# A change to a kernel

A Trainium2 kernel in raw Bass. Each change is traced through the code before it is run; then its result is given, and at the end why.

## The inputs

From the reference program:

~~~python
kernel_name = 'mk_xattn_ffn_d1_seqx_r8_0d5e2b'
~~~

The reference program's inputs, by name, type and shape:

~~~text
x: float32 [4, 256, 256]
ctx_512: float32 [4, 256, 64]
L0_xattn_W_k: float32 [64, 64]
L0_xattn_b_k: float32 [64]
L0_xattn_ln_gamma: float32 [256]
L0_xattn_ln_beta: float32 [256]
L0_ffn_router_w: float32 [32, 256]
L0_ffn_router_b: float32 [32]
L0_ffn_gate_w: float32 [32, 192, 256]
L0_ffn_up_w: float32 [32, 192, 256]
L0_ffn_down_w: float32 [32, 256, 192]
L0_ffn_shared_gate_w: float32 [192, 256]
L0_ffn_shared_up_w: float32 [192, 256]
L0_ffn_shared_down_w: float32 [256, 192]
~~~

## The kernel

This version passes the check below.

~~~python
from contextlib import ExitStack
import concourse.bass as bass
from concourse import mybir
F32 = mybir.dt.float32
BF16 = mybir.dt.bfloat16
I32 = mybir.dt.int32
U32 = mybir.dt.uint32
ALU = mybir.AluOpType
ACT = mybir.ActivationFunctionType
AX = mybir.AxisListType
P = 128
B, S, H = 4, 256, 256
D = 64
NE, TOPK, I = 32, 4, 192
ROUTED_SCALE = 1.8
T = B * S
NT = T // P
TB = S // P
HALF = NT // 2
RSQRT_BITS = 0x5F3759DF
HC = H // P
GU = 2 * I
ROUTES = T * TOPK
PAIRS = NE // 2
HALF_ROWS = 64
SPILL_PAIRS = 15
OFTEN = 4
SPILL_SLOTS = 64
TILES = NE + SPILL_SLOTS // 2
SLOTS = 8
RING = 8
LEAD = 3
GROUP = 4
SHARED = NE
LATE = 20
I0, I1 = 128, 64
LN_EPS, SIM_EPS = 1e-5, 1e-6
SIM_SCALE = float(H) ** -0.5
def build(nc, x, ctxT, wkT, bk, gamma, beta, routerT, router_b, w_gu, w_da, w_db, out):
    es = ExitStack()
    with es:
        def sb(name, shape, dt=F32):
            return es.enter_context(nc.sbuf_tensor(name, shape, dt))
        def pb(name):
            return es.enter_context(nc.psum_tensor(name, [P, 512], F32))
        def sem(name):
            return es.enter_context(nc.semaphore(name))
        rows_d = nc.dram_tensor("rows_d", [T, H], F32, kind="Internal").ap()
        y_d = nc.dram_tensor("y_d", [ROUTES + TILES * P, H], F32, kind="Internal").ap()
        wgu = sb("wgu", [P, (NE + 1) * HC * GU])
        wda = sb("wda", [P, (NE + 1) * H])
        wdb = sb("wdb", [P, PAIRS + 1, H])
        SCRATCH = (NE - LATE) * HC * GU
        at = [0]
        def scratch(parts, words, dt=F32):
            a = wgu[0:parts, LATE * HC * GU + at[0]:LATE * HC * GU + at[0] + words]
            at[0] += words
            assert at[0] <= SCRATCH
            return a if dt == F32 else a.bitcast(dt)
        ctxT_s = scratch(D + 1, T)
        wkT_s = scratch(D + 1, D)
        kvT = scratch(D, T)
        kv = scratch(P, NT * D)
        outT = scratch(D, T)
        gam = scratch(P, S)
        bet = scratch(P, S)
        z1 = scratch(P, 2 * S).rearrange("p (b s) -> p b s", b=2)
        z2 = scratch(P, NT * S).rearrange("p (k s) -> p k s", k=NT)
        logits = scratch(P, NT * NE).rearrange("p (k e) -> p k e", k=NT)
        stats = scratch(P, NT * 6).rearrange("p (k s) -> p k s", k=NT)
        mv_s = scratch(P, NT * 2).rearrange("p (k s) -> p k s", k=NT)
        rs_s = scratch(P, NT)
        newton = scratch(P, 3 * HALF).rearrange("p (v k) -> p v k", v=3)
        at[0] = 0
        NC = NT * TOPK
        oh = scratch(P, NC * NE // 2, BF16)
        prod = scratch(P, NC * NE)
        eqj = scratch(P, NC * TILES // 2, BF16)
        lists = scratch(P, NC * 2 * TILES // 2, BF16)
        eqr = scratch(P, NC * P // 2, BF16)
        cum = scratch(P, (NT + 1) * NE).rearrange("p (k e) -> p k e", k=NT + 1)
        slot = scratch(P, NT * NE).rearrange("p (k e) -> p k e", k=NT)
        slot_a = scratch(P, NT * NE).rearrange("p (k e) -> p k e", k=NT)
        slot_b = scratch(P, NT * NE).rearrange("p (k e) -> p k e", k=NT)
        over_i = scratch(P, NE, I32)
        over_f = scratch(P, NE)
        pre = scratch(P, 2 * (16 + NE)).rearrange("p (b e) -> p b e", b=2)
        jump = scratch(P, NE)
        place = scratch(P, NC)
        place_i = scratch(P, 3 * NC, I32).rearrange("p (v n) -> p v n", v=3)
        place_f = scratch(P, 2 * NC).rearrange("p (v n) -> p v n", v=2)
        idx_pk = scratch(P, 2 * TILES).rearrange("p (v j) -> p v j", v=2)
        idx_a = scratch(P, TILES)
        idx_b = scratch(P, TILES)
        slot_e = scratch(P, SPILL_SLOTS)
        oh4 = oh.rearrange("p (k c e) -> p k c e", k=NT, c=TOPK)
        hits = prod.bitcast(BF16).rearrange("p (s e) -> p s e", s=SPILL_SLOTS)
        prod4 = prod.rearrange("p (k c e) -> p k c e", k=NT, c=TOPK)
        prod3 = prod.rearrange("p (n e) -> p n e", n=NC)
        eqj3 = eqj.rearrange("p (n j) -> p n j", n=NC)
        lists4 = lists.rearrange("p (n v j) -> p n v j", n=NC, v=2)
        eqr3 = eqr.rearrange("p (n r) -> p n r", n=NC)
        xres = sb("xres", [P, NT, H])
        xn = sb("xn", [P, NT, H])
        xnT = sb("xnT", [P, HC, T])
        rt_w = sb("rt_w", [P, HC, NE])
        rt_b = sb("rt_b", [1, NE])
        ones_row = sb("ones_row", [1, P])
        ident = sb("ident", [P, P])
        lower = sb("lower", [P, P], BF16)
        ones = sb("ones", [P, P], BF16)
        iota_f = sb("iota_f", [P, P])
        iota_b = sb("iota_b", [P, P], BF16)
        pcol = sb("pcol", [P, 1])
        dummy = sb("dummy_row", [P, TILES])
        tile_no = sb("tile_no", [P, NT, TOPK], BF16)
        mv = sb("mv", [P, NT, 2])
        rs = sb("rs", [P, NT])
        nmax = sb("nmax", [P, NT])
        esum = sb("esum", [P, NT])
        rsum = sb("rsum", [P, NT])
        top = sb("top", [P, NT, 8])
        topi = sb("topi", [P, NT, 8], U32)
        w4 = sb("w4", [P, NT, TOPK])
        wsum = sb("wsum", [P, NT])
        idxf = sb("idxf", [P, NT, TOPK])
        idx = sb("idx", [P, TILES + 2 * LEAD], I32)
        to = sb("to", [P, TILES], I32)
        from_k = sb("from_k", [P, TILES], I32)
        slot_ei = sb("slot_ei", [P, SPILL_SLOTS], I32)
        spills = sb("spills", [P, 1], I32)
        xg = [xn[:, u, :] for u in range(RING)]
        xgT = sb("xgT", [P, 2, HC, P])
        sg = sb("sg", [P, 2, I])
        h = sb("h", [P, 2 * I])
        hT = sb("hT", [P, 4 * P])
        y = sb("y", [P, 4, H])
        landing = wgu[:, 0:NC * H].rearrange("p (k c h) -> p k c h", k=NT, c=TOPK)
        ps_x = [pb(f"ps_x{n}") for n in range(2)]
        ps_g = [pb(f"ps_g{n}") for n in range(2)]
        ps_h = [pb(f"ps_h{n}") for n in range(2)]
        ps_y = [pb(f"ps_y{n}") for n in range(2)]
        x_in = [sem(f"x_in{n}") for n in range(2)]
        ctx_in, affine_in, router_in = sem("ctx_in"), sem("affine_in"), sem("router_in")
        w_shared = sem("w_shared")
        w_group = [sem(f"w_group{n}") for n in range(LATE // GROUP)]
        w_pair = [sem(f"w_pair{n}") for n in range((NE - LATE) // 2)]
        w_slot = [sem(f"w_slot{n}") for n in range(SLOTS)]
        dve_const, pool_const = sem("dve_const"), sem("pool_const")
        xn_ready = sem("xn_ready")
        xT_done, xT_copied = sem("xT_done"), sem("xT_copied")
        kvT_done, kv_done, kv_copied = sem("kvT_done"), sem("kv_done"), sem("kv_copied")
        oT_done, oT_copied = sem("oT_done"), sem("oT_copied")
        sim_done, sim_read, z_ready, exp_done = sem("sim_done"), sem("sim_read"), sem("z_ready"), sem("exp_done")
        x2_ready, logit_done, logit_copied = sem("x2_ready"), sem("logit_done"), sem("logit_copied")
        top_ready, wexp_done, rows_in = sem("top_ready"), sem("wexp_done"), sem("rows_in")
        oh_ready, rank_done = sem("oh_ready"), sem("rank_done")
        eqj_ready, tile_part, places_ready, idx_done = sem("eqj_ready"), sem("tile_part"), sem("places_ready"), sem("idx_done")
        idx_ready, spill_ready = sem("idx_ready"), sem("spill_ready")
        dve_step, pool_step = sem("dve_step"), sem("pool_step")
        s_gu, s_silu, s_mul, s_hT, s_hTc, s_dn, s_sum = (
            sem(n) for n in ("s_gu", "s_silu", "s_mul", "s_hT", "s_hTc", "s_dn", "s_sum"))
        r_xT, r_xTc, r_gu, r_silu, r_mul, r_hT, r_hTc, r_dn, r_y = (
            sem(n) for n in ("r_xT", "r_xTc", "r_gu", "r_silu", "r_mul", "r_hT", "r_hTc", "r_dn", "r_y"))
        gathered = [sem(f"gathered{n}") for n in range(RING)]
        scattered = [sem(f"scattered{n}") for n in range(4)]
        y_in, final, out_done = [sem(f"y_in{n}") for n in range(NT)], sem("final"), sem("out_done")
        def w_up(e, c):
            return wgu[:, (e * HC + c) * GU:(e * HC + c + 1) * GU]
        def w_up_all(e):
            return wgu[:, e * HC * GU:(e + 1) * HC * GU]
        def w_down0(e):
            return wda[:, e * H:(e + 1) * H]
        def w_down1(e):
            at = e % 2 * I1
            return wdb[at:at + I1, e // 2, :]
        def spill_down1(s, n):
            at = s % 2 * I1
            return wdb[at:at + I1, 2 * (s % SLOTS) + n, :]
        shared_h = [h[:, n * I:(n + 1) * I] for n in range(2)]
        shared_hT0 = [hT[:, 2 * n * P:(2 * n + 1) * P] for n in range(2)]
        shared_hT1 = [hT[0:I1, (2 * n + 1) * P:(2 * n + 2) * P] for n in range(2)]
        h_first = [h[:, 0:I0], h[:, I0:2 * I0]]
        h_rest = [h[:, 2 * I0:2 * I0 + I1], h[:, 2 * I0 + I1:2 * I]]
        hT_first = [hT[:, 0:P], hT[:, P:2 * P]]
        hT_rest = [hT[0:I1, 2 * P:3 * P], hT[I1:2 * I1, 2 * P:3 * P]]
        block = es.enter_context(nc.Block())
        @block.sync
        def _(sp):
            xv = x.rearrange("(k p) h -> p k h", p=P)
            sp.dma_start(xres[:, 0:4, :], xv[:, 0:4, :]).then_inc(x_in[0], 16)
            sp.dma_start(ctxT_s[0:D, :], ctxT).then_inc(ctx_in, 16)
            sp.dma_start(wkT_s[0:D, :], wkT).then_inc(ctx_in, 16)
            sp.dma_start(wkT_s[D:D + 1, :], bk).then_inc(ctx_in, 16)
            sp.dma_start(xres[:, 4:8, :], xv[:, 4:8, :]).then_inc(x_in[1], 16)
            sp.dma_start(gam, gamma.to_broadcast([P, S])).then_inc(affine_in, 16)
            sp.dma_start(bet, beta.to_broadcast([P, S])).then_inc(affine_in, 16)
            sp.dma_start(rt_w[:, :, :], routerT).then_inc(router_in, 16)
            sp.dma_start(rt_b[:, :], router_b).then_inc(router_in, 16)
            by_pair = w_db[:, 0:NE * H].rearrange("i (m t h) -> i m t h", t=2, h=H)
            def load_group(g):
                a, b, done = g * GROUP, (g + 1) * GROUP, w_group[g]
                sp.dma_start(wgu[:, a * HC * GU:b * HC * GU], w_gu[:, a * HC * GU:b * HC * GU]).then_inc(done, 16)
                sp.dma_start(wda[:, a * H:b * H], w_da[:, a * H:b * H]).then_inc(done, 16)
                for t in range(2):
                    sp.dma_start(wdb[t * I1:(t + 1) * I1, a // 2:b // 2, :], by_pair[:, a // 2:b // 2, t, :]).then_inc(done, 16)
            sp.dma_start(w_up_all(SHARED), w_gu[:, SHARED * HC * GU:(SHARED + 1) * HC * GU]).then_inc(w_shared, 16)
            sp.dma_start(w_down0(SHARED), w_da[:, SHARED * H:(SHARED + 1) * H]).then_inc(w_shared, 16)
            sp.dma_start(w_down1(SHARED), w_db[:, SHARED * H:(SHARED + 1) * H]).then_inc(w_shared, 16)
            for g in range(LATE // GROUP):
                load_group(g)
            rv = rows_d.rearrange("(k p) h -> p k h", p=P)
            for n in range(2):
                sp.wait_ge(x2_ready, 4 * n + 4)
                sp.dma_start(rv[:, 4 * n:4 * n + 4, :], xn[:, 4 * n:4 * n + 4, :]).then_inc(rows_in, 16)
            sp.wait_ge(idx_done, 1)
            sp.wait_ge(spill_ready, 1)
            for e in range(LATE, NE):
                sp.wait_ge(r_dn, e - LATE + 1)
                done = w_pair[(e - LATE) // 2]
                sp.dma_start(w_up_all(e), w_gu[:, e * HC * GU:(e + 1) * HC * GU]).then_inc(done, 16)
                sp.dma_start(w_down0(e), w_da[:, e * H:(e + 1) * H]).then_inc(done, 16)
                sp.dma_start(w_down1(e), w_db[:, e * H:(e + 1) * H]).then_inc(done, 16)
            def load_spill(s):
                slot = s % SLOTS
                for n in range(2):
                    sp.wait_ge(r_dn, max(4 * slot + 4, NE - LATE + 2 * s + n + 1) if s < SLOTS else NE + s - SLOTS + 1)
                    e = nc.sync.value_load(slot_ei[0:1, 2 * s + n:2 * s + n + 1], min_val=0, max_val=NE - 1)
                    sp.dma_start(w_up_all(4 * slot + 2 * n), w_gu[:, bass.ds(e * (HC * GU), HC * GU)]).then_inc(w_slot[slot], 16)
                    sp.dma_start(w_down0(4 * slot + 2 * n), w_da[:, bass.ds(e * H, H)]).then_inc(w_slot[slot], 16)
                    sp.dma_start(spill_down1(s, n), w_db[:, bass.ds(e * H, H)]).then_inc(w_slot[slot], 16)
            n_pairs = nc.sync.value_load(spills[0:1, 0:1], min_val=0, max_val=SPILL_PAIRS)
            def spill_loads(first, end):
                for q in range(first, end):
                    with sp.If(n_pairs > q):
                        load_spill(2 * q)
                        load_spill(2 * q + 1)
            spill_loads(0, OFTEN)
            with sp.If(n_pairs > OFTEN):
                spill_loads(OFTEN, SPILL_PAIRS)
            for u in range(4):
                sp.wait_ge(scattered[u], ((n_pairs * 2 + (2 * PAIRS + 3 - u)) >> 2) * 16)
            yv = y_d[0:ROUTES, :].rearrange("(k c p) h -> p k c h", p=P, c=TOPK)
            for k in range(NT):
                sp.dma_start(landing[:, k, :, :], yv[:, k, :, :]).then_inc(y_in[k], 16)
            for u in range(RING):
                sp.wait_ge(gathered[u], ((n_pairs * 2 + (2 * (PAIRS + LEAD) + RING - 1 - u)) >> 3) * 16)
            ov = out.rearrange("(k p) h -> p k h", p=P)
            for q in range(4):
                sp.wait_ge(final, 2 * q + 2)
                sp.dma_start(ov[:, 2 * q:2 * q + 2, :], xres[:, 2 * q:2 * q + 2, :]).then_inc(out_done, 16)
            sp.wait_ge(out_done, 64)
        @block.gpsimd
        def _(pool):
            g = nc.gpsimd
            g.memset(ident[:, :], 0.0).then_inc(pool_step, 1)
            g.memset(lower[:, :], 1.0).then_inc(pool_step, 1)
            g.memset(ones[:, :], 1.0)
            pool.wait_ge(pool_step, 2)
            g.affine_select(out=ident[:, :], in_=ident[:, :], compare_op=ALU.not_equal, fill=1.0,
                            base=0, pattern=[[-1, P]], channel_multiplier=1)
            g.affine_select(out=lower[:, :], in_=lower[:, :], compare_op=ALU.is_gt, fill=0.0,
                            base=0, pattern=[[1, P]], channel_multiplier=-1)
            g.iota(iota_f[:, :], pattern=[[1, P]], base=0, channel_multiplier=0, allow_small_or_imprecise_dtypes=True)
            g.iota(iota_b[:, :], pattern=[[1, P]], base=0, channel_multiplier=0, allow_small_or_imprecise_dtypes=True)
            g.iota(pcol[:, :], pattern=[[0, 1]], base=0, channel_multiplier=1, allow_small_or_imprecise_dtypes=True)
            g.iota(dummy[:, :], pattern=[[P, TILES]], base=ROUTES + P, channel_multiplier=1, allow_small_or_imprecise_dtypes=True)
            g.iota(idx[:, TILES:TILES + 2 * LEAD], pattern=[[0, 2 * LEAD]], base=0, channel_multiplier=1)
            g.iota(tile_no[:, :, :], pattern=[[TOPK, NT], [1, TOPK]], base=1, channel_multiplier=0,
                   allow_small_or_imprecise_dtypes=True).then_inc(pool_const, 1)
            pool.wait_ge(eqj_ready, 1)
            g.tensor_tensor(lists4[:, :, 1, :], eqj3, tile_no[:, :, :].rearrange("p k c -> p (k c)").unsqueeze(2)
                            .to_broadcast([P, NC, TILES]), ALU.mult).then_inc(tile_part, 1)
            def gather(j):
                g.indirect_dma_start(xg[j % RING], None, rows_d, bass.IndirectOffsetOnAxis(ap=idx[:, j:j + 1], axis=0)).then_inc(
                    gathered[j % RING], 16)
            def scatter(j):
                pool.wait_ge(r_y, j + 1)
                g.indirect_dma_start(y_d, bass.IndirectOffsetOnAxis(ap=to[:, j:j + 1], axis=0), y[:, j % 4, :], None).then_inc(
                    scattered[j % 4], 16)
            def pair(m):
                scatter(2 * m)
                scatter(2 * m + 1)
                gather(2 * (m + LEAD))
                gather(2 * (m + LEAD) + 1)
            pool.wait_ge(rows_in, 16 * 2)
            pool.wait_ge(idx_ready, 1)
            for j in range(2 * LEAD):
                gather(j)
            for m in range(PAIRS):
                pair(m)
            pool.wait_ge(spill_ready, 1)
            n_pairs = g.value_load(spills[0:1, 0:1], min_val=0, max_val=SPILL_PAIRS)
            def spill_pairs(first, end):
                for q in range(first, end):
                    with pool.If(n_pairs > q):
                        pair(PAIRS + q)
            spill_pairs(0, OFTEN)
            with pool.If(n_pairs > OFTEN):
                spill_pairs(OFTEN, SPILL_PAIRS)
        @block.scalar
        def _(act):
            a = nc.scalar
            for n in range(2):
                act.wait_ge(kvT_done, n + 1)
                a.activation(kvT[:, n * 512:(n + 1) * 512], ps_h[n][0:D, :], ACT.Copy).then_inc(kv_copied, 1)
            act.wait_ge(kv_done, 1)
            a.activation(kv, ps_y[0][:, :], ACT.Copy).then_inc(kv_copied, 1)
            def copy_xT(n):
                k = n % NT
                act.wait_ge(xT_done, n + 1)
                a.activation(xnT[:, :, k * P:(k + 1) * P], ps_x[n % 2][:, 0:HC * P].rearrange("p (c t) -> p c t", c=HC),
                             ACT.Copy).then_inc(xT_copied, 1)
            def copy_outT(b):
                act.wait_ge(oT_done, b + 1)
                a.activation(outT[:, b * S:(b + 1) * S], ps_y[(b + 1) % 2][0:D, 0:S], ACT.Copy,
                             scale=SIM_SCALE).then_inc(oT_copied, 1)
            for n in range(2):
                for k in range(n * HALF, (n + 1) * HALF):
                    copy_xT(k)
                for b in range(2 * n, 2 * n + 2):
                    copy_outT(b)
            for k in range(NT):
                act.wait_ge(z_ready, k + 1)
                a.activation(z2[:, k, :], z2[:, k, :], ACT.Exp, bias=nmax[:, k:k + 1],
                             accum_out=esum[:, k:k + 1]).then_inc(exp_done, 1)
            for k in range(NT + 1):
                if k < NT:
                    copy_xT(NT + k)
                if k >= 1:
                    act.wait_ge(logit_done, k)
                    a.activation(logits[:, k - 1, :], ps_h[(k - 1) % 2][:, 0:NE], ACT.Copy).then_inc(logit_copied, 1)
            act.wait_ge(top_ready, 1)
            a.activation(w4[:, :, :], w4[:, :, :], ACT.Exp).then_inc(wexp_done, 1)
            for s in range(NT):
                act.wait_ge(s_gu, s + 1)
                if s >= 2:
                    act.wait_ge(s_mul, s - 1)
                a.activation(sg[:, s % 2, :], ps_g[s % 2][:, 0:I], ACT.Silu).then_inc(s_silu, 1)
                act.wait_ge(s_hT, s + 1)
                a.activation(shared_hT0[s % 2], ps_h[s % 2][:, 0:P], ACT.Copy)
                a.activation(shared_hT1[s % 2], ps_h[s % 2][0:I1, P:2 * P], ACT.Copy).then_inc(s_hTc, 1)
            def copy_rows_T(j):
                act.wait_ge(r_xT, j + 1)
                a.activation(xgT[:, j % 2, :, :], ps_x[j % 2][:, 0:HC * P].rearrange("p (c t) -> p c t", c=HC), ACT.Copy).then_inc(r_xTc, 1)
            def silu(j):
                act.wait_ge(r_gu, j + 1)
                if j >= 2:
                    act.wait_ge(r_mul, j - 1)
                a.activation(sg[:, j % 2, :], ps_g[j % 2][:, 0:I], ACT.Silu).then_inc(r_silu, 1)
            def pair(m):
                silu(2 * m)
                silu(2 * m + 1)
                act.wait_ge(r_hT, 2 * m + 1)
                a.activation(hT_first[0], ps_h[0][:, 0:P], ACT.Copy).then_inc(r_hTc, 1)
                copy_rows_T(2 * m + 2)
                act.wait_ge(r_hT, 2 * m + 2)
                a.activation(hT[:, P:3 * P], ps_h[1][:, 0:2 * P], ACT.Copy).then_inc(r_hTc, 1)
                copy_rows_T(2 * m + 3)
            copy_rows_T(0)
            copy_rows_T(1)
            for m in range(PAIRS):
                pair(m)
            act.wait_ge(spill_ready, 1)
            n_pairs = a.value_load(spills[0:1, 0:1], min_val=0, max_val=SPILL_PAIRS)
            def spill_pairs(first, end):
                for q in range(first, end):
                    with act.If(n_pairs > q):
                        pair(PAIRS + q)
            spill_pairs(0, OFTEN)
            with act.If(n_pairs > OFTEN):
                spill_pairs(OFTEN, SPILL_PAIRS)
        @block.tensor
        def _(pe):
            t = nc.tensor
            pe.wait_ge(ctx_in, 48)
            pe.wait_ge(dve_const, 1)
            for n in range(2):
                t.matmul(ps_h[n][0:D, :], wkT_s, ctxT_s[:, n * 512:(n + 1) * 512], start=True, stop=True).then_inc(kvT_done, 1)
            for k in range(NT):
                last = t.matmul(ps_y[0][:, k * D:(k + 1) * D], ctxT_s[:, k * P:(k + 1) * P], wkT_s, start=True, stop=True)
            last.then_inc(kv_done, 1)
            def transpose_x(n):
                k = n % NT
                if n < NT:
                    pe.wait_ge(xn_ready, n + 1)
                else:
                    pe.wait_ge(x2_ready, k + 1)
                if n >= 2:
                    pe.wait_ge(xT_copied, n - 1)
                for c in range(HC):
                    last = t.transpose(ps_x[n % 2][:, c * P:(c + 1) * P], xn[:, k, c * P:(c + 1) * P], ident[:, :])
                last.then_inc(xT_done, 1)
            def attend(b):
                pe.wait_ge(xT_copied, 2 * b + 2)
                pe.wait_ge(kv_copied, 3)
                if b >= 2:
                    pe.wait_ge(oT_copied, b - 1)
                for c in range(TB):
                    k = TB * b + c
                    last = t.matmul(ps_y[(b + 1) % 2][0:D, 0:S], kv[:, k * D:(k + 1) * D], xnT[:, c, b * S:(b + 1) * S],
                                    start=(c == 0), stop=(c == TB - 1))
                last.then_inc(oT_done, 1)
            def sim_bank(k):
                return (ps_g, ps_y)[k // HALF][k % HALF // 2][:, k % 2 * S:(k % 2 + 1) * S]
            def similarity(k):
                b = k // TB
                pe.wait_ge(oT_copied, b + 1 if k < HALF else B)
                t.matmul(sim_bank(k), outT[:, k * P:(k + 1) * P], kvT[:, b * S:(b + 1) * S],
                         start=True, stop=True).then_inc(sim_done, 1)
            def route(k):
                pe.wait_ge(xT_copied, NT + k + 1)
                if k == 0:
                    pe.wait_ge(router_in, 32)
                if k >= 2:
                    pe.wait_ge(logit_copied, k - 1)
                for c in range(HC):
                    t.matmul(ps_h[k % 2][:, 0:NE], xnT[:, c, k * P:(k + 1) * P], rt_w[:, c, :], start=(c == 0), stop=False)
                t.matmul(ps_h[k % 2][:, 0:NE], ones_row[:, :], rt_b[:, :], start=False, stop=True).then_inc(logit_done, 1)
            pe.wait_ge(pool_const, 1)
            for k in range(HALF):
                transpose_x(k)
            for b in range(2):
                attend(b)
                similarity(2 * b)
                similarity(2 * b + 1)
            for k in range(HALF, NT):
                transpose_x(k)
            attend(2)
            attend(3)
            for k in range(HALF, NT):
                similarity(k)
            for k in range(NT + 1):
                if k < NT:
                    transpose_x(NT + k)
                if k >= 1:
                    route(k - 1)
            def shared_up(s):
                if s == 0:
                    pe.wait_ge(sim_read, NT)
                if s >= 2:
                    pe.wait_ge(s_mul, s - 1)
                for c in range(HC):
                    last = t.matmul(ps_g[s % 2][:, 0:GU], xnT[:, c, s * P:(s + 1) * P], w_up(SHARED, c),
                                    start=(c == 0), stop=(c == HC - 1))
                last.then_inc(s_gu, 1)
            def shared_transpose(s):
                pe.wait_ge(s_mul, s + 1)
                pe.wait_ge(logit_copied, NT)
                t.transpose(ps_h[s % 2][:, 0:P], shared_h[s % 2][:, 0:I0], ident[:, :])
                t.transpose(ps_h[s % 2][0:I1, P:2 * P], shared_h[s % 2][:, I0:I], ident[:, :]).then_inc(s_hT, 1)
            def shared_down(s):
                pe.wait_ge(s_hTc, s + 1)
                if s >= 2:
                    pe.wait_ge(s_sum, s - 1)
                t.matmul(ps_y[s % 2][:, 0:H], shared_hT0[s % 2], w_down0(SHARED), start=True, stop=False)
                t.matmul(ps_y[s % 2][:, 0:H], shared_hT1[s % 2], w_down1(SHARED), start=False, stop=True).then_inc(s_dn, 1)
            def rank():
                pe.wait_ge(oh_ready, 1)
                pe.wait_ge(xT_copied, 2 * NT)
                for part, m in enumerate((lower, ones)):
                    for c in range(TOPK):
                        last = t.matmul(ps_x[0][:, part * NT * NE:(part + 1) * NT * NE], m[:, :], oh4[:, :, c, :],
                                        start=(c == 0), stop=(c == TOPK - 1))
                last.then_inc(rank_done, 1)
            def make_lists():
                pe.wait_ge(places_ready, 1)
                pe.wait_ge(tile_part, 1)
                for n in range(NC):
                    last = t.matmul(ps_x[1][:, 0:2 * TILES], eqr3[:, n, :], lists4[:, n, :, :], start=(n == 0), stop=(n == NC - 1))
                last.then_inc(idx_done, 1)
            pe.wait_ge(w_shared, 48)
            for s in range(NT):
                shared_up(s)
                if s >= 1:
                    shared_down(s - 1)
                shared_transpose(s)
                if s == 1:
                    rank()
                if s == 6:
                    make_lists()
            shared_down(NT - 1)
            def rows_T(j):
                pe.wait_ge(gathered[j % RING], 16 * (j // RING + 1))
                if j >= 2:
                    pe.wait_ge(r_xTc, j - 1)
                for c in range(HC):
                    last = t.transpose(ps_x[j % 2][:, c * P:(c + 1) * P], xg[j % RING][:, c * P:(c + 1) * P], ident[:, :])
                last.then_inc(r_xT, 1)
            def up(j):
                pe.wait_ge(r_xTc, j + 1)
                if j >= 2:
                    pe.wait_ge(r_mul, j - 1)
                for c in range(HC):
                    last = t.matmul(ps_g[j % 2][:, 0:GU], xgT[:, j % 2, c, :], w_up(j, c), start=(c == 0), stop=(c == HC - 1))
                last.then_inc(r_gu, 1)
            def spill_up(j):
                s = j - NE
                slot = s % SLOTS
                pe.wait_ge(w_slot[slot], 96 * (s // SLOTS + 1))
                pe.wait_ge(r_xTc, j + 1)
                pe.wait_ge(r_mul, j - 1)
                for c in range(HC):
                    for n in range(2):
                        rows = slice(n * HALF_ROWS, (n + 1) * HALF_ROWS)
                        last = t.matmul(ps_g[j % 2][rows, 0:GU], xgT[:, j % 2, c, rows], w_up(4 * slot + 2 * n, c),
                                        start=(c == 0), stop=(c == HC - 1))
                last.then_inc(r_gu, 1)
            def down(m):
                for n in range(2):
                    j = 2 * m + n
                    pe.wait_ge(r_hTc, j + 1)
                    if m >= 1:
                        pe.wait_ge(r_y, j - 1)
                    t.matmul(ps_y[n][:, 0:H], hT_first[n], w_down0(j), start=True, stop=False)
                for n in range(2):
                    t.matmul(ps_y[n][:, 0:H], hT_rest[n], w_down1(2 * m + n), start=False, stop=True).then_inc(r_dn, 1)
            def spill_down(m):
                for n in range(2):
                    j = 2 * m + n
                    slot = (j - NE) % SLOTS
                    pe.wait_ge(r_hTc, j + 1)
                    pe.wait_ge(r_y, j - 1)
                    for part in range(2):
                        rows = slice(part * HALF_ROWS, (part + 1) * HALF_ROWS)
                        t.matmul(ps_y[n][rows, 0:H], hT_first[n][:, rows], w_down0(4 * slot + 2 * part), start=True, stop=False)
                for n in range(2):
                    for part in range(2):
                        rows = slice(part * HALF_ROWS, (part + 1) * HALF_ROWS)
                        last = t.matmul(ps_y[n][rows, 0:H], hT_rest[n][:, rows], spill_down1(2 * m + n - NE, part), start=False, stop=True)
                    last.then_inc(r_dn, 1)
            def pair(m, spill):
                a, b = 2 * m, 2 * m + 1
                (spill_up if spill else up)(a)
                (spill_up if spill else up)(b)
                pe.wait_ge(r_mul, a + 1)
                t.transpose(ps_h[0][:, 0:P], h_first[0], ident[:, :]).then_inc(r_hT, 1)
                rows_T(a + 2)
                rows_T(b + 2)
                pe.wait_ge(r_mul, b + 1)
                t.transpose(ps_h[1][:, 0:P], h_first[1], ident[:, :])
                t.transpose(ps_h[1][:, P:2 * P], h[:, 2 * I0:2 * I], ident[:, :]).then_inc(r_hT, 1)
                (spill_down if spill else down)(m)
            pe.wait_ge(s_sum, NT)
            rows_T(0)
            rows_T(1)
            for m in range(PAIRS):
                if 2 * m >= LATE:
                    pe.wait_ge(w_pair[m - LATE // 2], 96)
                elif m % 2 == 0:
                    pe.wait_ge(w_group[m // 2], 64)
                pair(m, False)
            pe.wait_ge(spill_ready, 1)
            n_pairs = t.value_load(spills[0:1, 0:1], min_val=0, max_val=SPILL_PAIRS)
            def spill_pairs(first, end):
                for q in range(first, end):
                    with pe.If(n_pairs > q):
                        pair(PAIRS + q, True)
            spill_pairs(0, OFTEN)
            with pe.If(n_pairs > OFTEN):
                spill_pairs(OFTEN, SPILL_PAIRS)
        @block.vector
        def _(dve):
            v = nc.vector
            steps = [0]
            def step_of(ins):
                steps[0] += 1
                ins.then_inc(dve_step, 1)
                return steps[0]
            def link(ins):
                dve.wait_ge(dve_step, step_of(ins))
            v.memset(ctxT_s[D:D + 1, :], 1.0).then_inc(dve_const, 1)
            v.memset(ones_row[:, :], 1.0)
            v.memset(pre[:, :, :], 0.0)
            def rsqrt(where, variance, eps):
                arg, y0, part = newton[:, 0, :], where, newton[:, 1, :]
                link(v.tensor_scalar(arg, variance, eps, None, ALU.add))
                link(v.tensor_scalar(newton[:, 2, :].bitcast(I32), arg.bitcast(I32), 1, None, ALU.arith_shift_right))
                link(v.tensor_scalar(y0.bitcast(I32), newton[:, 2, :].bitcast(I32), -1.0, float(RSQRT_BITS), ALU.mult, ALU.add))
                for n in range(3):
                    link(v.scalar_tensor_tensor(part, y0, -0.5, y0, ALU.mult, ALU.mult))
                    link(v.tensor_tensor(part, part, arg, ALU.mult))
                    last = v.scalar_tensor_tensor(y0, part, 1.5, y0, ALU.add, ALU.mult)
                    if n < 2:
                        link(last)
                return last
            def variances(m, n):
                return m[:, n * HALF:(n + 1) * HALF, 1:2].rearrange("p k o -> p (k o)")
            def normalise(k, done):
                v.tensor_scalar(xn[:, k, :], xres[:, k, :], mv[:, k, 0:1], rs[:, k:k + 1],
                                ALU.subtract, ALU.mult).then_inc(done, 1)
            for n in range(2):
                half = range(n * HALF, (n + 1) * HALF)
                dve.wait_ge(x_in[n], 16)
                for k in half:
                    last = v.bn_stats(stats[:, k, :], xres[:, k, :])
                link(last)
                for k in half:
                    last = v.bn_aggr(mv[:, k, :], stats[:, k, :])
                link(last)
                link(rsqrt(rs[:, n * HALF:(n + 1) * HALF], variances(mv, n), LN_EPS))
                for k in half:
                    normalise(k, xn_ready)
            dve.wait_ge(affine_in, 32)
            for n in range(2):
                half = range(n * HALF, (n + 1) * HALF)
                sim = {k: (ps_g, ps_y)[n][k % HALF // 2][:, k % 2 * S:(k % 2 + 1) * S] for k in half}
                for k in half:
                    dve.wait_ge(sim_done, k // 2 * 2 + 2)
                    last = v.bn_stats(stats[:, k, :], sim[k])
                link(last)
                for k in half:
                    last = v.bn_aggr(mv_s[:, k, :], stats[:, k, :])
                link(last)
                link(rsqrt(rs_s[:, n * HALF:(n + 1) * HALF], variances(mv_s, n), SIM_EPS))
                z2_step = {}
                for k in [*half, None]:
                    if k is not None:
                        if k - 2 in half:
                            dve.wait_ge(dve_step, z2_step[k - 2])
                        v.scalar_tensor_tensor(z1[:, k % 2, :], sim[k], mv_s[:, k, 0:1], gam, ALU.subtract, ALU.mult).then_inc(sim_read, 1)
                    before = (n + 1) * HALF - 1 if k is None else k - 1
                    if before in half:
                        dve.wait_ge(sim_read, before + 1)
                        z2_step[before] = step_of(v.scalar_tensor_tensor(
                            z2[:, before, :], z1[:, before % 2, :], rs_s[:, before:before + 1], bet, ALU.mult, ALU.add))
                    if before - 1 in half:
                        dve.wait_ge(dve_step, z2_step[before - 1])
                        v.tensor_reduce(nmax[:, before - 1:before], z2[:, before - 1, :], AX.X, ALU.max, negate=True).then_inc(z_ready, 1)
                dve.wait_ge(dve_step, z2_step[half[-1]])
                v.tensor_reduce(nmax[:, half[-1]:half[-1] + 1], z2[:, half[-1], :], AX.X, ALU.max, negate=True).then_inc(z_ready, 1)
            for n in range(2):
                half = range(n * HALF, (n + 1) * HALF)
                dve.wait_ge(exp_done, (n + 1) * HALF)
                link(v.reciprocal(rsum[:, half[0]:half[0] + HALF], esum[:, half[0]:half[0] + HALF]))
                dve.wait_ge(xn_ready, (n + 1) * HALF)
                for k in half:
                    last = v.scalar_tensor_tensor(xres[:, k, :], z2[:, k, :], rsum[:, k:k + 1], xres[:, k, :], ALU.mult, ALU.add)
                link(last)
                for k in half:
                    last = v.bn_stats(stats[:, k, :], xres[:, k, :])
                link(last)
                for k in half:
                    last = v.bn_aggr(mv[:, k, :], stats[:, k, :])
                link(last)
                link(rsqrt(rs[:, n * HALF:(n + 1) * HALF], variances(mv, n), LN_EPS))
                for k in half:
                    dve.wait_ge(xT_done, k + 1)
                    normalise(k, x2_ready)
            for k in range(NT):
                dve.wait_ge(logit_copied, k + 1)
                link(v.max(top[:, k, :], logits[:, k, :]))
                last = v.max_index(topi[:, k, :], top[:, k, :], logits[:, k, :])
            link(last)
            v.tensor_tensor(w4[:, :, :], top[:, :, 0:TOPK], top[:, :, 0:1].to_broadcast([P, NT, TOPK]),
                            ALU.subtract).then_inc(top_ready, 1)
            link(v.tensor_copy(idxf[:, :, :], topi[:, :, 0:TOPK]))
            dve.wait_ge(pool_const, 1)
            experts = iota_f[:, 0:NE].unsqueeze(1)
            v.tensor_tensor(oh.rearrange("p (n e) -> p n e", n=NC), experts.to_broadcast([P, NC, NE]),
                            idxf[:, :, :].rearrange("p k c -> p (k c)").unsqueeze(2).to_broadcast([P, NC, NE]),
                            ALU.is_equal).then_inc(oh_ready, 1)
            def shared_product(s):
                dve.wait_ge(s_silu, s + 1)
                v.tensor_tensor(shared_h[s % 2], ps_g[s % 2][:, I:GU], sg[:, s % 2, :], ALU.mult).then_inc(s_mul, 1)
            def shared_sum(s):
                dve.wait_ge(s_dn, s + 1)
                v.tensor_tensor(xres[:, s, :], ps_y[s % 2][:, 0:H], xres[:, s, :], ALU.add).then_inc(s_sum, 1)
            shared_product(0)
            dve.wait_ge(wexp_done, 1)
            link(v.tensor_reduce(wsum[:, :], w4[:, :, :], AX.X, ALU.add))
            link(v.reciprocal(wsum[:, :], wsum[:, :]))
            link(v.scalar_tensor_tensor(w4[:, :, :], w4[:, :, :], ROUTED_SCALE,
                                        wsum[:, :].unsqueeze(2).to_broadcast([P, NT, TOPK]), ALU.mult, ALU.mult))
            shared_product(1)
            shared_sum(0)
            shared_product(2)
            shared_sum(1)
            dve.wait_ge(rank_done, 1)
            ranks = ps_x[0][:, 0:NT * NE].rearrange("p (k e) -> p k e", k=NT)
            totals = ps_x[0][:, NT * NE:2 * NT * NE].rearrange("p (k e) -> p k e", k=NT)
            link(v.memset(cum[:, 0, :], 0.0))
            for k in range(NT):
                link(v.tensor_tensor(cum[:, k + 1, :], cum[:, k, :], totals[:, k, :], ALU.add))
            shared_product(3)
            link(v.tensor_scalar(over_i[:, :], cum[:, NT, :], float(HALF_ROWS - 1 - P), None, ALU.add))
            link(v.tensor_scalar(over_i[:, :], over_i[:, :], 6, None, ALU.arith_shift_right))
            link(v.tensor_scalar(over_f[:, :], over_i[:, :], 0.0, None, ALU.max))
            link(v.tensor_copy(pre[:, 0, 16:], over_f[:, :]))
            for n in range(5):
                a, b = n % 2, 1 - n % 2
                link(v.tensor_tensor(pre[:, b, 16:], pre[:, a, 16:], pre[:, a, 16 - (1 << n):16 + NE - (1 << n)], ALU.add))
            incl = pre[:, 1, 16:]
            shared_sum(2)
            link(v.tensor_tensor(jump[:, :], incl, over_f[:, :], ALU.subtract))
            link(v.scalar_tensor_tensor(jump[:, :], jump[:, :], HALF_ROWS / P, iota_f[:, 0:NE], ALU.mult, ALU.subtract))
            link(v.tensor_scalar(jump[:, :], jump[:, :], float(P), float((NE - 1) * P), ALU.mult, ALU.add))
            link(v.tensor_tensor(slot[:, :, :], ranks, cum[:, 0:NT, :], ALU.add))
            v.scalar_tensor_tensor(slot_a[:, :, :], slot[:, :, :], float(P), jump[:, :].unsqueeze(1).to_broadcast([P, NT, NE]),
                                   ALU.is_ge, ALU.mult)
            link(v.scalar_tensor_tensor(slot_b[:, :, :], experts.to_broadcast([P, NT, NE]), float(P), slot[:, :, :],
                                        ALU.mult, ALU.add))
            link(v.tensor_tensor(slot[:, :, :], slot_a[:, :, :], slot_b[:, :, :], ALU.add))
            shared_product(4)
            link(v.tensor_tensor(prod4, oh4, slot[:, :, :].unsqueeze(2).to_broadcast([P, NT, TOPK, NE]), ALU.mult))
            link(v.tensor_reduce(place[:, :], prod3, AX.X, ALU.add))
            link(v.tensor_copy(place_i[:, 0, :], place[:, :]))
            v.tensor_scalar(place_i[:, 1, :], place_i[:, 0, :], P - 1, None, ALU.bitwise_and)
            link(v.tensor_scalar(place_i[:, 2, :], place_i[:, 0, :], 7, None, ALU.arith_shift_right))
            link(v.tensor_copy(place_f[:, :, :], place_i[:, 1:3, :]))
            v.tensor_tensor(eqj3, iota_b[:, 0:TILES].unsqueeze(1).to_broadcast([P, NC, TILES]),
                            place_f[:, 1, :].unsqueeze(2).to_broadcast([P, NC, TILES]), ALU.is_equal).then_inc(eqj_ready, 1)
            shared_sum(3)
            shared_product(5)
            link(v.tensor_tensor(eqr3, iota_b[:, :].unsqueeze(1).to_broadcast([P, NC, P]),
                                 place_f[:, 0, :].unsqueeze(2).to_broadcast([P, NC, P]), ALU.is_equal))
            dve.wait_ge(eqj_ready, 1)
            v.tensor_scalar(lists4[:, :, 0, :], eqj3, pcol[:, :], None, ALU.mult).then_inc(places_ready, 1)
            shared_sum(4)
            shared_product(6)
            shared_sum(5)
            link(v.tensor_tensor(hits, incl.unsqueeze(1).to_broadcast([P, SPILL_SLOTS, NE]),
                                 iota_f[:, 0:SPILL_SLOTS].unsqueeze(2).to_broadcast([P, SPILL_SLOTS, NE]), ALU.is_le))
            link(v.tensor_reduce(slot_e[:, :], hits, AX.X, ALU.add))
            link(v.tensor_scalar(slot_e[:, :], slot_e[:, :], float(NE - 1), None, ALU.min))
            shared_product(7)
            dve.wait_ge(idx_done, 1)
            link(v.tensor_copy(idx_pk[:, :, :], ps_x[1][:, 0:2 * TILES].rearrange("p (v j) -> p v j", v=2)))
            v.scalar_tensor_tensor(idx_a, idx_pk[:, 1, :], float(P), idx_pk[:, 0, :], ALU.mult, ALU.add)
            link(v.scalar_tensor_tensor(idx_b, idx_pk[:, 1, :], 0.0, dummy[:, :], ALU.is_equal, ALU.mult))
            link(v.scalar_tensor_tensor(to[:, :], idx_a, -float(P), idx_b, ALU.add, ALU.add))
            link(v.tensor_scalar(from_k[:, :], to[:, :], 2, T - P, ALU.arith_shift_right, ALU.bitwise_and))
            v.scalar_tensor_tensor(idx[:, 0:TILES], to[:, :], P - 1, from_k[:, :], ALU.bitwise_and, ALU.bitwise_or).then_inc(idx_ready, 1)
            shared_sum(6)
            v.tensor_copy(slot_ei[:, :], slot_e[:, :])
            link(v.tensor_scalar(spills[:, :], pre[:, 1, 15 + NE:16 + NE], 3.0, None, ALU.add))
            v.tensor_scalar(spills[:, :], spills[:, :], 2, None, ALU.arith_shift_right).then_inc(spill_ready, 1)
            shared_sum(7)
            def product(j):
                dve.wait_ge(r_silu, j + 1)
                n = j % 2
                v.tensor_tensor(h_first[n], ps_g[n][:, I:I + I0], sg[:, n, 0:I0], ALU.mult)
                v.tensor_tensor(h_rest[n], ps_g[n][:, I + I0:GU], sg[:, n, I0:I], ALU.mult).then_inc(r_mul, 1)
            def evict(j):
                dve.wait_ge(r_dn, j + 1)
                if j >= 4:
                    dve.wait_ge(scattered[j % 4], 16 * (j // 4))
                v.tensor_copy(y[:, j % 4, :], ps_y[j % 2][:, 0:H]).then_inc(r_y, 1)
            def pair(m):
                product(2 * m)
                product(2 * m + 1)
                evict(2 * m)
                evict(2 * m + 1)
            for m in range(PAIRS):
                pair(m)
            dve.wait_ge(spill_ready, 1)
            n_pairs = v.value_load(spills[0:1, 0:1], min_val=0, max_val=SPILL_PAIRS)
            def spill_pairs(first, end):
                for q in range(first, end):
                    with dve.If(n_pairs > q):
                        pair(PAIRS + q)
            spill_pairs(0, OFTEN)
            with dve.If(n_pairs > OFTEN):
                spill_pairs(OFTEN, SPILL_PAIRS)
            def add_route(k, c):
                ins = v.scalar_tensor_tensor(xres[:, k, :], landing[:, k, c, :], w4[:, k, c:c + 1], xres[:, k, :], ALU.mult, ALU.add)
                return ins
            added = {}
            for q in range(NT // 2):
                for c in range(TOPK):
                    for k in (2 * q, 2 * q + 1):
                        if c == 0:
                            dve.wait_ge(y_in[k], 16)
                        else:
                            dve.wait_ge(dve_step, added[k])
                        if c < TOPK - 1:
                            added[k] = step_of(add_route(k, c))
                        else:
                            add_route(k, c).then_inc(final, 1)
def kernel(x, ctx_512, L0_xattn_W_k, L0_xattn_b_k, L0_xattn_ln_gamma, L0_xattn_ln_beta, L0_ffn_router_w,
           L0_ffn_router_b, L0_ffn_gate_w, L0_ffn_up_w, L0_ffn_down_w, L0_ffn_shared_gate_w,
           L0_ffn_shared_up_w, L0_ffn_shared_down_w):
    import numpy as np
    from concourse import bacc
    from concourse.bass_utils import run_bass_kernel_spmd
    def all_experts(routed, shared):
        return np.concatenate([np.asarray(routed), np.asarray(shared)[None]], axis=0)
    gate_up = np.concatenate([all_experts(L0_ffn_gate_w, L0_ffn_shared_gate_w),
                              all_experts(L0_ffn_up_w, L0_ffn_shared_up_w)], axis=1)
    down = all_experts(L0_ffn_down_w, L0_ffn_shared_down_w)
    arrays = {
        "x": np.asarray(x).reshape(T, H),
        "ctxT": np.asarray(ctx_512).transpose(2, 0, 1).reshape(D, T),
        "wkT": np.asarray(L0_xattn_W_k).T,
        "bk": np.asarray(L0_xattn_b_k).reshape(1, D),
        "gamma": np.asarray(L0_xattn_ln_gamma).reshape(1, S),
        "beta": np.asarray(L0_xattn_ln_beta).reshape(1, S),
        "routerT": np.asarray(L0_ffn_router_w).T.reshape(HC, P, NE).transpose(1, 0, 2),
        "router_b": np.asarray(L0_ffn_router_b).reshape(1, NE),
        "w_gu": gate_up.reshape(NE + 1, GU, HC, P).transpose(3, 0, 2, 1).reshape(P, -1),
        "w_da": down[:, :, :I0].transpose(2, 0, 1).reshape(I0, -1),
        "w_db": down[:, :, I0:].transpose(2, 0, 1).reshape(I1, -1),
    }
    arrays = {f"in_{n}": np.ascontiguousarray(a) for n, a in arrays.items()}
    nc = bacc.Bacc("TRN2", target_bir_lowering=False, num_devices=1)
    ins = [nc.dram_tensor(n, a.shape, mybir.dt.from_np(a.dtype), kind="ExternalInput").ap() for n, a in arrays.items()]
    out = nc.dram_tensor("out", (T, H), F32, kind="ExternalOutput").ap()
    build(nc, *ins, out)
    r = run_bass_kernel_spmd(nc, [arrays], core_ids=[0])
    return r.results[0]["out"].reshape(B, S, H)
~~~

## The check

Each version is built for the chip and then run in the instruction-level simulator with its race detector on. The run must end, and the outputs must be finite and agree with the reference within bounds. A version can fail by a data race, a semaphore race, a deadlock, NaN or inf, wrong values, a read of memory that it has not written, or a refusal by the build. The simulator fills memory that was never written with NaN and refuses most reads of bytes that still belong to an earlier tile.

## Change 1, to the kernel above

~~~diff
--- before.py
+++ after.py
@@ -25,6 +25,7 @@
 HALF_ROWS = 64
 SPILL_PAIRS = 15
 OFTEN = 4
+ON_PE = (5, 6, 7)
 SPILL_SLOTS = 64
 TILES = NE + SPILL_SLOTS // 2
 SLOTS = 8
@@ -109,6 +110,7 @@
         ident = sb("ident", [P, P])
         lower = sb("lower", [P, P], BF16)
         ones = sb("ones", [P, P], BF16)
+        wide = sb("wide", [P, 512], BF16)
         iota_f = sb("iota_f", [P, P])
         iota_b = sb("iota_b", [P, P], BF16)
         pcol = sb("pcol", [P, 1])
@@ -135,6 +137,7 @@
         h = sb("h", [P, 2 * I])
         hT = sb("hT", [P, 4 * P])
         y = sb("y", [P, 4, H])
+        diagonal = sb("diagonal", [P, len(ON_PE), TOPK, P])
         landing = wgu[:, 0:NC * H].rearrange("p (k c h) -> p k c h", k=NT, c=TOPK)
         ps_x = [pb(f"ps_x{n}") for n in range(2)]
         ps_g = [pb(f"ps_g{n}") for n in range(2)]
@@ -164,6 +167,7 @@
             sem(n) for n in ("r_xT", "r_xTc", "r_gu", "r_silu", "r_mul", "r_hT", "r_hTc", "r_dn", "r_y"))
         gathered = [sem(f"gathered{n}") for n in range(RING)]
         scattered = [sem(f"scattered{n}") for n in range(4)]
+        diagonals, summed = sem("diagonals"), sem("summed")
         y_in, final, out_done = [sem(f"y_in{n}") for n in range(NT)], sem("final"), sem("out_done")
         def w_up(e, c):
             return wgu[:, (e * HC + c) * GU:(e * HC + c + 1) * GU]
@@ -241,7 +245,7 @@
             for u in range(4):
                 sp.wait_ge(scattered[u], ((n_pairs * 2 + (2 * PAIRS + 3 - u)) >> 2) * 16)
             yv = y_d[0:ROUTES, :].rearrange("(k c p) h -> p k c h", p=P, c=TOPK)
-            for k in range(NT):
+            for k in range(0, NT, 2):
                 sp.dma_start(landing[:, k, :, :], yv[:, k, :, :]).then_inc(y_in[k], 16)
             for u in range(RING):
                 sp.wait_ge(gathered[u], ((n_pairs * 2 + (2 * (PAIRS + LEAD) + RING - 1 - u)) >> 3) * 16)
@@ -256,6 +260,7 @@
             g.memset(ident[:, :], 0.0).then_inc(pool_step, 1)
             g.memset(lower[:, :], 1.0).then_inc(pool_step, 1)
             g.memset(ones[:, :], 1.0)
+            g.memset(wide[:, :], 0.0)
             pool.wait_ge(pool_step, 2)
             g.affine_select(out=ident[:, :], in_=ident[:, :], compare_op=ALU.not_equal, fill=1.0,
                             base=0, pattern=[[-1, P]], channel_multiplier=1)
@@ -370,6 +375,11 @@
             spill_pairs(0, OFTEN)
             with act.If(n_pairs > OFTEN):
                 spill_pairs(OFTEN, SPILL_PAIRS)
+            for u in range(4):
+                act.wait_ge(scattered[u], ((n_pairs * 2 + (2 * PAIRS + 3 - u)) >> 2) * 16)
+            yv = y_d[0:ROUTES, :].rearrange("(k c p) h -> p k c h", p=P, c=TOPK)
+            for k in range(1, NT, 2):
+                a.dma_start(landing[:, k, :, :], yv[:, k, :, :]).then_inc(y_in[k], 16)
         @block.tensor
         def _(pe):
             t = nc.tensor
@@ -559,6 +569,15 @@
             spill_pairs(0, OFTEN)
             with pe.If(n_pairs > OFTEN):
                 spill_pairs(OFTEN, SPILL_PAIRS)
+            for _ in range(44):
+                t.matmul(ps_g[0][:, :], ones[:, :], wide[:, :], start=True, stop=True)
+            pe.wait_ge(diagonals, 1)
+            for n, k in enumerate(ON_PE):
+                pe.wait_ge(y_in[k], 16)
+                for c in range(TOPK):
+                    last = t.matmul(ps_x[n][:, 0:H] if n < 2 else ps_h[0][:, 0:H], diagonal[:, n, c, :], landing[:, k, c, :],
+                                    start=(c == 0), stop=(c == TOPK - 1))
+                last.then_inc(summed, 1)
         @block.vector
         def _(dve):
             v = nc.vector
@@ -753,6 +772,11 @@
                 evict(2 * m + 1)
             for m in range(PAIRS):
                 pair(m)
+                if 6 <= m < 6 + len(ON_PE):
+                    for c in range(TOPK):
+                        last = v.tensor_scalar(diagonal[:, m - 6, c, :], ident[:, :], w4[:, ON_PE[m - 6], c:c + 1], None, ALU.mult)
+                    if m == 5 + len(ON_PE):
+                        last.then_inc(diagonals, 1)
             dve.wait_ge(spill_ready, 1)
             n_pairs = v.value_load(spills[0:1, 0:1], min_val=0, max_val=SPILL_PAIRS)
             def spill_pairs(first, end):
@@ -766,9 +790,9 @@
                 ins = v.scalar_tensor_tensor(xres[:, k, :], landing[:, k, c, :], w4[:, k, c:c + 1], xres[:, k, :], ALU.mult, ALU.add)
                 return ins
             added = {}
-            for q in range(NT // 2):
+            for pair_of in ((0, 1), (2, 3), (4,)):
                 for c in range(TOPK):
-                    for k in (2 * q, 2 * q + 1):
+                    for k in pair_of:
                         if c == 0:
                             dve.wait_ge(y_in[k], 16)
                         else:
@@ -777,6 +801,9 @@
                             added[k] = step_of(add_route(k, c))
                         else:
                             add_route(k, c).then_inc(final, 1)
+            for n, k in enumerate(ON_PE):
+                dve.wait_ge(summed, n + 1)
+                v.tensor_tensor(xres[:, k, :], (ps_x[n] if n < 2 else ps_h[0])[:, 0:H], xres[:, k, :], ALU.add).then_inc(final, 1)
 def kernel(x, ctx_512, L0_xattn_W_k, L0_xattn_b_k, L0_xattn_ln_gamma, L0_xattn_ln_beta, L0_ffn_router_w,
            L0_ffn_router_b, L0_ffn_gate_w, L0_ffn_up_w, L0_ffn_down_w, L0_ffn_shared_gate_w,
            L0_ffn_shared_up_w, L0_ffn_shared_down_w):
~~~

### Trace

1. Hunks in order.
- `ON_PE = (5, 6, 7)` is a new constant.
- SBUF gains `wide` (bf16 [128,512]) and `diagonal` (fp32 [128,3,4,128]).
- Semaphores gain `diagonals` and `summed`.
- SP now loads `landing` only for k = 0, 2, 4, 6.
- Pool clears `wide`.
- ACT waits on `scattered` and issues the loads for k = 1, 3, 5, 7.
- PE runs 44 matmuls into `ps_g[0]`, then sums into `ps_x[0]`, `ps_x[1]` and `ps_h[0]`.
- DVE builds `diagonal` at m = 6, 7, 8.
- The DVE tail covers k = 0..4 with `add_route` and k = 5..7 with one add from PSUM.

2. Space per partition. `wgu` 101376, `wda` 33792 and `wdb` 17408 bytes give 152576. `xres`, `xn` and `xnT` add 24576. The routed buffers add 11264 and the small tensors about 5 KiB, so about 193.5 KB stood before. The growth is 1024 + 6144 = 7168, giving about 200.6 KB against about 208 KiB. It fits by about 12 KB. Semaphores rise by two from fewer than 110.

3. Is `wide` written before PE reads it? `g.memset(wide[:, :], 0.0)` carries no increment, but `pool_const` is raised by the later `iota` on `tile_no`. Each Q7 core works through its instructions in order and that completion joins all eight cores. PE has `pe.wait_ge(pool_const, 1)`. `ones` is covered the same way. Both operands are bf16, and the output is 512 fp32 columns, exactly one bank.

4. Do the 44 matmuls meet a reader of `ps_g[0]`? Its last readers are `silu(2m)` and `product(2m)`. PE's `pair` has `pe.wait_ge(r_mul, a + 1)` and `b + 1`, and `product` follows `r_silu`. With zero spill pairs, m = 15 supplies these waits; with some, the last taken branch does. Nobody reads the bank afterwards.

5. Is the diagonal right? At m = 6, c = 0..3 take `ident * w4[:, 5, c]`; m = 7 takes k = 6 and m = 8 takes k = 7. `5 + len(ON_PE)` is 8, so the last write raises `diagonals` to 1, and in-order completion on DVE covers the earlier eleven. `w4` was finished under `link`, and `ident` is behind DVE's `pool_const` wait. `lhsT.T @ rhs` gives row p as w4[p] times landing[p], and four of them accumulate with start only at c = 0. The result is the same sum as `add_route`. The operands are fp32 on both sides.

6. Are ACT's loads into `landing` safe? `landing` covers 8192 words, experts 0..10. For n_pairs = 0 the wait is (35 - u) >> 2 = 8 for every u, so 128: 32 scatters over four semaphores. For n_pairs = 1, u = 0 and 1 both give 9 ((37-0)>>2 = 9, (36)>>2 = 9) and u = 2 gives 35>>2 = 8, matching tiles 32 and 33. Each scatter follows `r_y`, which follows `r_dn`, which follows PE's weight waits and reads. The old contents are thus finished with, including the SP spill loads. The DRAM rows have landed. `y_in[k]` gets one DMA of 16 each, from one queue, so no semaphore mixes sources.

7. The tail counts. Pairs (0,1), (2,3), (4,) give `final` 1..5, and the PE rows give 6, 7, 8. SP waits for 2, 4, 6, 8; at 6 both k = 4 and k = 5 are done. For (4,), c = 1 waits on `added[4]` from c = 0. `summed` reaches 1, 2, 3 in the order of banks that DVE reads. While PE fills `ps_x[1]`, DVE reads `ps_x[0]`, another bank. No cycle appears: PE waits for DMAs that depend on the scatters and on none of PE's new matmuls.

8. Who last read `ps_h[0]`? ACT's `hT_first[0]` copy raised `r_hTc` to 2m+1, and `down` or `spill_down` waits `r_hTc, j + 1`. That bank closes.

9. Who last read `ps_x[0]`? The last pair's `rows_T(2m+2)` writes it, and ACT's `copy_rows_T(2m + 2)` reads it. After that read ACT does the `hT[:, P:3 * P]` copy, which raises `r_hTc` to 2m+2. ScalarE is strict FIFO, and PE waits for that value before its down matmuls of n = 1. The read is finished by then.

10. Who last read `ps_x[1]`? PE's `rows_T(2m+3)` writes it and ACT's `copy_rows_T(2m + 3)` reads it, raising only `r_xTc`. It is the last activation of the last pair. In a middle trip, `up(2m+3)` waits `r_xTc, j + 1`, which protects the bank. After the last pair no `up` follows. With n_pairs = 0 the copy is of tile 33, raising `r_xTc` to 34, while PE's last `r_xTc` waits are `up(31)` for 32 and `rows_T(33)` for 32. No PE wait sees 34.

11. Does the new path supply the order otherwise? At n = 1, k = 6, PE waits `y_in[6]`, a DMA of SP. SP waited on `scattered` and `gathered`. Scatter 31 needs `r_y` 32, `r_dn` 32 and `r_hTc` 32, all raised before or independently of the copy of tile 33. `gathered` only precedes the transpose. So this chain misses the copy.

12. Could `y_in[5]`, waited by PE at n = 0, close it? It comes from `a.dma_start` on ACT after the copy in program order. The Trainium skill's PSUM page says a sequencer waits for earlier instructions to be dispatched, not completed, so an increment on a trailing nop does not signal completion. The DMA of k = 5 waits on `scattered` only, never on `r_xTc`. The activation's read and `t.matmul(ps_x[n][:, 0:H] ...)` at n = 1 therefore share bank `ps_x[1]`, all quadrants, with only ACT's issue order between them. In time they lie microseconds apart, with DMA round trips and 44 matmuls between, so values would come out right. The question is only whether the detector grants issue order on ACT as completion. The kernel's own `link` after dependent DVE operations points to a detector that asks for completion.

13. Weighing. Values, counts, space and operand legality close. One hole stays: ACT's last copy out of `ps_x[1]` against PE's new matmul into it, with no wait on the final `r_xTc`. It is present for every n_pairs, and nothing else competes to be met first. The forecast is a data race on that bank, held moderately, because a detector that counts ACT's issue order before its DMA would let the version pass.

Verdict before the run: it fails with a data race (chance of passing: 42 in 100).

### Result

The version failed with a data race.

~~~text
PsumBankConflict: PSUM bank conflict (core 0): PE WRITE(ps_x1) and the earlier Activation READ(ps_x1) both use PSUM bank 1, partitions 0-31, and nothing orders them: the earlier instruction is Activation instruction #186 and engine PE is only synchronized with Activation instructions through #185.
Prior Instruction I-2549 : ACT Activation wait:S[r_xT]>=42 out=[dt.float32@xgT_set+256:[[512, 128], [1, 256]]] in=[dt.float32@ps_x1_set:[[512, 128], [1, 256]], 0, 1, 0] func=ActivationFunctionType.Copy  update:S[r_xTc]++1
Current Instruction I-4256 :  PE Matmult wait:S[y_in6]>=16 out=[dt.float32@ps_x1_set:[[512, 128], [1, 256]]] in=[dt.float32@wgu_set+6144:[[25344, 128], [1, 256]], dt.float32@diagonal_set+512:[[1536, 128], [1, 128]]] start_tensor_calc=True stop_tensor_calc=False tile_size=(128, 128) tile_position=(0, 0) 
~~~

## Trying a fix

Step 10 found it: `r_xT` >= 42 is the copy of tile 41 at n_pairs 4, Activation #186; #185 is the `hT` copy PE does await; `y_in6` is n = 1. PE must await the final `r_xTc`, 34 + 2 * n_pairs; waiting keeps the chosen banks.

~~~diff
--- before.py
+++ after.py
@@ -572,4 +572,5 @@
             for _ in range(44):
                 t.matmul(ps_g[0][:, :], ones[:, :], wide[:, :], start=True, stop=True)
+            pe.wait_ge(r_xTc, n_pairs * 2 + (2 * PAIRS + 2))
             pe.wait_ge(diagonals, 1)
             for n, k in enumerate(ON_PE):
~~~

Two initial copies plus two per pair raise `r_xTc` to exactly 34 + 2 * n_pairs, 42 here, so PE resumes only after the last read of `ps_x[1]`. ACT needs only PE transposes issued earlier, hence no cycle. The same kind of register expression already serves SP's waits. `ps_g[0]`, `ps_x[0]` and `ps_h[0]` are ordered by the existing waits. The remaining risk is a register-valued wait on PE or a later fault in the tail, which weighs little. Chance of passing: 88 in 100.

The patched version passed the check.

The run confirms that the added wait orders PE's write to `ps_x[1]` after ACT's last read, and that the register-valued wait builds; the patched version was not run on a chip. It cures the fault and keeps the whole change. The wait stands before n = 0, whose bank `ps_x[0]` does not need it; it could stand before n = 1.

## Why change 1 failed

The rule is the message's: a PSUM writer must be synchronized with the completion of the bank's earlier reader on another engine. The PSUM page likewise asks for semaphore guards by bank and quadrant. Before the change the next `up(j)` or `spill_up(j)` protected the bank, and after the last pair PE wrote no `ps_x` bank.

That page makes a real overlap a collision error on chip. Here DMA round trips and 44 matmuls lie between, so one looks unlikely, but nothing printed guarantees it.

The trace in hindsight. Steps 10 and 13 hold. Step 10's example, zero spill pairs and value 34, is one case; the message's run had four pairs and value 42.

Step 11 is false in "SP waited on `scattered` and `gathered`": the `landing` loads are issued after the `scattered` waits but before the `gathered` loop, so `y_in[6]` carries nothing from that loop. Its conclusion stands.

Step 12 left open whether ACT's issue order before the k = 5 load counts as completion; the message settles that it does not for this checker. Its "values would come out right" is a guess, not run. Step 9's ordering of `ps_x[0]` agrees with synchronization through #185, and the failing run reported nothing at the n = 0 write to that bank, which PE issues before the one at n = 1. The patched run cannot test it apart, because the added wait stands before n = 0 too.

To carry over. When a change reuses a PSUM bank after a pipelined loop, find the bank's last reader in the final trip and the wait that sees that reader's increment, or the increment of a later engine instruction in the same strict FIFO, as `r_hTc` does for `ps_x[0]`; a wait carried by the next trip is missing after the last one.
